# A change to a kernel

A Trainium2 kernel in Tile for eight cores. Each change is traced through the code before it is run; then its result is given, and at the end why.

## The inputs

From the reference program:

~~~python
kernel_name = 'mk_seq_postln_d1_jaxref_r8_450cb3'
_drawn_inputs = setup_float32
def setup_float32(seed: int=0):
    np.random.seed(seed)
    _w = jnp.asarray
    def _L0_attn_setup():
        import jax, jax.numpy as jnp
        import numpy as np
        import math
        EMBED_DIM = 128
        NUM_HEADS = 16
        HEAD_DIM = EMBED_DIM // NUM_HEADS
        key = jax.random.key(0)
        ks = jax.random.split(key, 5)
        B, S, D = (2, 256, EMBED_DIM)
        s = 1.0 / math.sqrt(D)
        x = jax.random.normal(ks[0], (B, S, D), dtype=jnp.float32)
        W_qkv = jax.random.normal(ks[1], (3 * D, D), dtype=jnp.float32) * s
        b_qkv = jax.random.normal(ks[2], (3 * D,), dtype=jnp.float32) * 0.01
        W_out = jax.random.normal(ks[3], (D, D), dtype=jnp.float32) * s
        b_out = jax.random.normal(ks[4], (D,), dtype=jnp.float32) * 0.01
        return {'x': x, 'W_qkv': W_qkv, 'b_qkv': b_qkv, 'W_out': W_out, 'b_out': b_out}
    _L0_attn_in = _L0_attn_setup()
    def _L0_ffn_setup():
        import jax, jax.numpy as jnp
        import numpy as np
        TOP_K = 8
        key = jax.random.key(0)
        ks = jax.random.split(key, 6)
        B, S, D, F, E = (2, 128, 128, 64, 64)
        x = jax.random.normal(ks[0], (B, S, D), dtype=jnp.float32)
        centroids = jax.random.normal(ks[1], (E, D), dtype=jnp.float32) * 0.05
        expert_biases = jnp.zeros((E,), dtype=jnp.float32)
        Ws_up = jax.random.normal(ks[2], (D, F), dtype=jnp.float32) / np.sqrt(D)
        Ws_down = jax.random.normal(ks[3], (F, D), dtype=jnp.float32) / np.sqrt(F)
        W_up = jax.random.normal(ks[4], (E, D, F), dtype=jnp.float32) / np.sqrt(D)
        W_down = jax.random.normal(ks[5], (E, F, D), dtype=jnp.float32) / np.sqrt(F)
        return {'x': x, 'centroids': centroids, 'expert_biases': expert_biases, 'Ws_up': Ws_up, 'Ws_down': Ws_down, 'W_up': W_up, 'W_down': W_down}
    _L0_ffn_in = _L0_ffn_setup()
    _d = {'L0_attn_x': _L0_attn_in['x'], 'L0_attn_W_qkv': _L0_attn_in['W_qkv'], 'L0_attn_b_qkv': _L0_attn_in['b_qkv'], 'L0_attn_W_out': _L0_attn_in['W_out'], 'L0_attn_b_out': _L0_attn_in['b_out'], 'L0_ffn_centroids': _L0_ffn_in['centroids'], 'L0_ffn_expert_biases': _L0_ffn_in['expert_biases'], 'L0_ffn_Ws_up': _L0_ffn_in['Ws_up'], 'L0_ffn_Ws_down': _L0_ffn_in['Ws_down'], 'L0_ffn_W_up': _L0_ffn_in['W_up'], 'L0_ffn_W_down': _L0_ffn_in['W_down']}
    _x0 = _d['L0_attn_x']
    _d['L0_attn_x'] = jax.random.normal(jax.random.fold_in(jax.random.key(0), 1), (4, 1024, 128), dtype=_x0.dtype)
    del _x0
    return _d
def setup_float32(seed=0):
    import zlib
    import numpy as np
    out = dict(_drawn_inputs(seed))
    spreads = {'L0_ffn_expert_biases': (0.0, 0.1)}
    factors = {}
    for name, (base, spread) in spreads.items():
        noise = np.random.default_rng([zlib.crc32(name.encode()), seed]).standard_normal(out[name].shape)
        drawn = base * np.exp(spread * noise) if base else spread * noise
        out[name] = jnp.asarray(drawn.astype(out[name].dtype))
    for name, factor in factors.items():
        out[name] = (out[name] * factor).astype(out[name].dtype)
    return out
def setup_inputs():
    return {k: jnp.asarray(v).astype(jnp.bfloat16) for k, v in setup_float32(0).items()}
~~~

## The kernel

This version passes the check below. Parts that the changes do not touch are left out, as marked.

~~~python
from collections import deque
from itertools import chain
import numpy as np
import ml_dtypes
import concourse.bass as bass
import concourse.tile as tile
from concourse import mybir
from concourse.masks import make_identity
BF = mybir.dt.bfloat16
F32 = mybir.dt.float32
ACTF = mybir.ActivationFunctionType
ALU = mybir.AluOpType
AX = mybir.AxisListType
ET = mybir.EngineType
S = 1024
H = 16
E = 64
NQ = 512
GROUPS = [(0, 256), (256, 128), (384, 128)]
NA = 384
MOE_ORDER = {ET.PE, ET.Activation, ET.DVE}
KD = 9
KF = 32
RT8 = float(np.sqrt(8.0))
SHIFT = 40.0
SMAX = 96.0
RDEN_HI = float(np.exp(8.0 + SHIFT))
DEN_HI = float(np.exp(80.0))
DIST = [(SMAX + 8.0 + 24.0) * 2.0 ** (0.5 * h) for h in range(H)]
NB = 6
TORD = (3, 2, 1, 0)
def input_shard_spec():
    return {"L0_attn_x": (("core_a", "core_b"), None, None)}
def _bf(a):
    return np.asarray(a, dtype=np.float32).astype(ml_dtypes.bfloat16)
def _tables():
# ... lines 37 to 62 left out
    pt = np.zeros((8, 128, 256), np.float32)
# ... lines 64 to 68 left out
    return ct, _bf(tabs), _bf(mask), _bf(pt)
def _segments(q0, q1, hp):
    segs = []
    dist = max(DIST[hp], DIST[hp + 1])
# ... lines 73 to 85 left out
    units, cur, used = [], [], 0
# ... lines 87 to 99 left out
def kernel(tc, ins, outs):
# ... lines 101 to 110 left out
    slope_d = nc.inline_tensor(
        np.concatenate([np.tile(slopes[None, :], (128, 1)), ((rows >= 0) & (rows < KD)).astype(np.float32)], axis=1), name="slope_tab"
# ... lines 113 to 116 left out
    cw_d = [nc.dram_tensor(f"cw_scratch{g}", [2, 32, n], BF) for g, (_, n) in enumerate(GROUPS[:-1])]
# ... lines 118 to 123 left out
    ):
        def st(shape, dt, name):
            return cst.tile(shape, dt, name=name)
        xs = st([128, 8, 128], BF, "xs")
        pt = st([128, 256], BF, "pt")
        wq = st([128, 3, 128], BF, "wq")
        idb = st([128, 128], BF, "idb")
# ... lines 131 to 135 left out
        wo = st([128, 128], BF, "wo")
        bvc = st([128, 1], BF, "bvc")
        boutb = st([128, 128], BF, "boutb")
        cen = st([64, 128], BF, "cen")
# ... lines 140 to 168 left out
        wpad = st([128, 2, 4, 128], BF, "wpad")
# ... lines 170 to 174 left out
        vaug = st([128, 8, H, 32], BF, "vaug")
# ... lines 176 to 193 left out
        idf = st([128, 128], F32, "idf")
        pf = st([128, 128], F32, "pf")
        cvec = st([128, 3, 4], F32, "cvec")
        xT = st([128, S], BF, "xT")
        qT = st([128, 2, 4, NQ], BF, "qT")
        kT = st([128, 4, S], BF, "kT")
        wvo = st([128, 2, 128], BF, "wvo")
# ... lines 201 to 206 left out
        cenT = st([128, 64], F32, "cenT")
        biasb = st([128, 128], F32, "biasb")
        cwb = [st([128, 32, n], BF, f"cwb{g}") for g, (_, n) in enumerate(GROUPS[:-1])]
        at = [st([128, n // 128, H, 8], BF, f"at{g}") for g, (_, n) in enumerate(GROUPS)]
        osb_all = st([128, 4, NQ], F32, "osb")
        osb = [osb_all[:, :, c0:c0 + n] for c0, n in GROUPS]
        def s_tile(name):
            return psS.tile([128, 2, 512], F32, name=name, tag="S")
        sus = []
        for g, (c0, n) in enumerate(GROUPS):
# ... lines 217 to 224 left out
        for i, (g, t, us, _, _) in enumerate(sus):
# ... lines 226 to 228 left out
        def scores(i):
            g, t, us, _, _ = sus[i]
            tiles = []
            work = [[], []]
            for hh in range(2):
                if us[hh] is None:
                    tiles.append(None)
                    continue
                sp = s_tile("sp")
                tiles.append(sp)
                for kb, a, b, kind, off in us[hh][0]:
                    for e in range(2):
                        work[hh].append((sp[:, e, off:off + b - a], 32 * (2 * hh + e), kb, a, b, kind))
            for j in range(0, max(len(w) for w in work), 2):
                for hh in range(2):
                    for o, r0, kb, a, b, kind in work[hh][j:j + 2]:
                        kk = KD if kind == "d" else KF
                        nc.tensor.matmul(
                            o, lhsT=kT[r0:r0 + kk, t, kb * 128:(kb + 1) * 128],
                            rhs=qT[r0:r0 + kk, 1 if kind == "m" else 0, t, a:b],
                            start=True, stop=True,
                        )
            return tiles
        def exps(i, tiles):
            g, t, us, _, _ = sus[i]
            ps = []
            for hh in range(2):
                if us[hh] is None:
                    ps.append(None)
                    continue
                unit, used = us[hh]
                p = wk.tile([128, 2, 512], BF, name="p", tag="p", bufs=8)
                nc.scalar.activation(p[:, :, 0:used], tiles[hh][:, :, 0:used], ACTF.Exp, scale=float(1.0 / RT8))
                ps.append(p)
            return ps
        def masks(i, ps):
            g, t, us, _, _ = sus[i]
            for hh in range(2):
                if us[hh] is None:
                    continue
                hp = 4 * t + 2 * hh
                p = ps[hh]
                for kb, a, b, kind, off in us[hh][0]:
                    if kind == "d":
                        m0 = a - 128 * kb
                        nc.vector.tensor_mul(
                            p[:, :, off:off + b - a], p[:, :, off:off + b - a], mask[:, hp:hp + 2, m0:m0 + b - a]
                        )
        def exact_attention():
            dist = wk.tile([128, 1920], F32, name="dist", tag="dist", bufs=1)
            nc.sync.dma_start(out=dist[:], in_=dist_d[:, :])
            slope = wk.tile([128, H + 4], F32, name="slope", tag="slope", bufs=1)
            nc.sync.dma_start(out=slope[:], in_=slope_d[:, :])
            osx = wk.tile([32, H, 128], F32, name="osx", tag="osx", bufs=1)
            with tc.For_i(0, 4) as jj:
                with tc.For_i(0, 4) as t, tc.For_i(0, 4) as gi:
                    qm = wk.tile([128, 128], BF, name="xqm", tag="xqm", bufs=1)
# ... lines 286 to 289 left out
                    vt = wk.tile([128, 8, 32], BF, name="xvt", tag="xvt", bufs=1)
# ... lines 291 to 297 left out
                    sb = wk.tile([128, 2, 512], F32, name="xsb", tag="xsb", bufs=1)
# ... lines 299 to 302 left out
                    mx = wk.tile([128, 1], F32, name="xmx", tag="xmx")
                    nc.vector.tensor_reduce(mx[:], sb[:].rearrange("p a n -> p (a n)"), axis=AX.X, op=ALU.max)
                    nc.vector.tensor_scalar(mx[:], mx[:], -1.0 / RT8, None, op0=ALU.mult)
                    p = wk.tile([128, 2, 512], BF, name="p", tag="p", bufs=8)
                    nc.scalar.activation(p[:], sb[:], ACTF.Exp, bias=mx[:], scale=1.0 / RT8)
                    tp = psS.tile([128, 8, 128], BF, name="xtp", tag="S")
# ... lines 309 to 311 left out
                    p2 = wk.tile([128, 8, 128], BF, name="p", tag="p", bufs=8)
                    nc.vector.tensor_copy(p2[:], tp[:])
                    o = psO.tile([32, 128], F32, name="xo", tag="O")
# ... lines 315 to 331 left out
        def norm_out(dn, j0, nt):
            stats = wk.tile([128, nt, 6], F32, name="stats2", tag="stats2")
            mv = wk.tile([128, nt, 2], F32, name="mv2", tag="mv2")
            for j in range(nt):
                nc.vector.bn_stats(stats[:, j, :], dn[:, j, :])
                nc.vector.bn_aggr(mv[:, j, :], stats[:, j, :])
            rstd = rstd_of(mv, nt)
            yield
            for j in range(nt):
                nc.vector.tensor_scalar(
                    res[:, j0 + j, :], dn[:, j, :], mv[:, j, 0:1], rstd[:, j:j + 1], op0=ALU.subtract, op1=ALU.mult
                )
# ... lines 344 to 347 left out
        def shared(g0, c0, n, shs=None):
            sh = s_tile("sh")[0:64, 0, 0:n]
            nc.tensor.matmul(sh, lhsT=wsu[:], rhs=x1b[:, c0:c0 + n], start=True, stop=True)
            if shs is None:
                shs = wk.tile([64, n], BF, name=f"shs{g0}", tag=f"shs{g0}", bufs=1)
            nc.scalar.activation(shs[:], sh, ACTF.Silu)
            return shs
        def up(k, hs=None):
            g, u = mu[k]
            c0, n = GROUPS[g]
            npu = 1024 // n
            uv = s_tile("up")[:].rearrange("p a b -> p (a b)").rearrange("p (i n) -> p i n", n=n)
            for i in range(npu):
                pr = u * npu + i
                nc.tensor.matmul(
                    uv[:, i, :], lhsT=wu[:, 2 * pr:2 * pr + 2, :].rearrange("p e f -> p (e f)"),
                    rhs=x1b[:, c0:c0 + n], start=True, stop=True,
                )
            if hs is None:
                hs = wk.tile([128, npu, n], BF, name="hs", tag="hs", bufs=5)
            nc.scalar.activation(hs[:], uv, ACTF.Silu)
            return hs
# ... lines 370 to 383 left out
        def gate(k, hs, gs=None, bv=None):
            g, u = mu[k]
            c0, n = GROUPS[g]
            npu = 1024 // n
            if gs is None:
                gs = wk.tile([128, npu, n], BF, name="gs", tag="gs", bufs=4)
            if g < len(cwb):
                nc.vector.tensor_mul(gs[:], hs[:], cwb[g][:, u * npu:(u + 1) * npu, :])
            else:
                nc.vector.tensor_mul(gs[:], hs[:], bv)
            return gs
# ... lines 395 to 446 left out
        with tc.manual_schedule(engines={ET.PE, ET.Activation, ET.DVE}):
            nc.scalar.activation(warm[:], warm[:], ACTF.Exp)
            wu0 = s_tile("wu0")
            def warm_up(k):
                for _ in range(k):
                    nc.tensor.matmul(wu0[:, 0, :], lhsT=zero[:, 0:128], rhs=zero[:], start=True, stop=True)
            warm_up(6)
            wT = psM.tile([128, 3, 128], BF, name="wT", tag="M")
# ... lines 455 to 463 left out
            for half in range(2):
# ... lines 465 to 474 left out
                if half == 0:
                    for c in range(2):
                        nc.vector.tensor_copy(
                            xT[:, 256 * c:256 * c + 256].rearrange("d (p b) -> d b p", b=4),
                            xps[0].rearrange("d (b p) -> d b p", b=4)[:, :, 64 * c:64 * c + 64],
                        )
                    bp = psO.tile([128, 4, 2], F32, name="bp", tag="O")
                    for t in range(4):
                        nc.tensor.matmul(bp[:, t, :], lhsT=idpad[:, t, :], rhs=bcol[:], start=True, stop=True)
                    for w, a in ((0, 1), (1, 0), (2, 0)):
                        nc.vector.tensor_add(cvec[:, w, :], ctab[:, w, :], bp[:, :, a])
                    k0 = s_tile("k0")
                    for c in (0, 256):
                        nc.tensor.matmul(k0[:, 0, c:c + 256], lhsT=wpad[:, 1, TORD[0], :], rhs=xT[:, c:c + 256], start=True, stop=True)
                        nc.tensor.matmul(k0[:, 1, c:c + 256], lhsT=wpad[:, 0, TORD[0], :], rhs=xT[:, c:c + 256], start=True, stop=True)
            for _ in range(2):
                nc.tensor.matmul(xpt[:, 1, :], lhsT=zero[:, 0:128], rhs=zero[:], start=True, stop=True)
            nc.scalar.copy(
                xT[:, 512:1024].rearrange("d (p b) -> d b p", b=4), xps[1].rearrange("d (b p) -> d b p", b=4)
            )
            def evac_k(t, ps, c0, a, b):
                nc.vector.scalar_tensor_tensor(
                    kT[:, t, c0 + a:c0 + b], ps[:, a:b], cvec[:, 0, t:t + 1], tabs[:, c0 + a:c0 + b], op0=ALU.add, op1=ALU.add
                )
            def proj_k(t, c0, ps):
                nc.tensor.matmul(ps, lhsT=wpad[:, 1, t, :], rhs=xT[:, c0:c0 + 512], start=True, stop=True)
                evac_k(t, ps, c0, 0, 512)
            def evac_q(t, ps, w, a, b):
                nc.vector.scalar_tensor_tensor(
                    qT[:, w, t, a:b], ps[:, a:b], cvec[:, 1 + w, t:t + 1], tabs[:, S + a:S + b],
                    op0=ALU.add, op1=ALU.add if w == 0 else ALU.subtract,
                )
            def proj_v(half, ps):
                for j in range(4):
                    kb = half * 4 + j
                    nc.tensor.matmul(
                        ps[:, j * 128:(j + 1) * 128], lhsT=xT[:, kb * 128:(kb + 1) * 128], rhs=wvo[:, 0, :], start=True, stop=True
                    )
                nc.vector.tensor_copy(
                    vaug[:, half * 4:half * 4 + 4, :, 0:8], ps.rearrange("p (b h m) -> p b h m", b=4, m=8)
                )
            q0 = k0[:, 1, :]
            evac_k(TORD[0], k0[:, 0, :], 0, 0, 256)
            for w in range(2):
                evac_q(TORD[0], q0, w, 0, 256)
            tiles = scores(0)
            evac_k(TORD[0], k0[:, 0, :], 0, 256, 512)
            m1 = psM.tile([128, 512], F32, name="m1", tag="M")
            proj_v(0, m1[:])
            for w in range(2):
                evac_q(TORD[0], q0, w, 256, 512)
            def fill_setup():
                ps = psM.tile([128, 512], F32, name="f", tag="M")
                proj_k(TORD[0], 512, ps[:])
                nc.vector.tensor_copy(idf[:], idb[:])
                yield 0.8
                ps = psM.tile([128, 512], F32, name="f", tag="M")
                proj_v(1, ps[:])
                yield 0.81
                for t in TORD[1:]:
                    ps = psM.tile([128, 512], F32, name="f", tag="M")
                    proj_k(t, 0, ps[:])
                    yield 0.82
                    ps = psM.tile([128, 512], F32, name="f", tag="M")
                    nc.tensor.matmul(ps[:], lhsT=wpad[:, 0, t, :], rhs=xT[:, 0:512], start=True, stop=True)
                    for w in range(2):
                        evac_q(t, ps[:], w, 0, 512)
                    yield 1.6
                    ps = psM.tile([128, 512], F32, name="f", tag="M")
                    proj_k(t, 512, ps[:])
                    yield 0.83
                for t in range(2):
                    nc.gpsimd.tensor_mul(sqq[:, t, :], qT[:, 0, t, :], qT[:, 0, t, :])
                    nc.gpsimd.tensor_mul(sqk[:, t, :], kT[:, t, :], kT[:, t, :])
                nc.vector.tensor_add(pf[:], pt[:, 0:128], pt[:, 128:256])
                nc.gpsimd.tensor_copy(sel[:], idb[0:64, 0:64].unsqueeze(2).broadcast_to([64, E, 64]))
                ps = psM.tile([128, 128], BF, name="f", tag="M")
                nc.tensor.transpose(ps[:], wo[:], idb[:])
                nc.vector.tensor_copy(wvo[:, 1, :], ps[:])
                bvr = wk.tile([128, 128], BF, name="bvr", tag="bvr")
                nc.vector.tensor_copy(bvr[:], bvc[:].broadcast_to([128, 128]))
                yield 1.2
                ps = psM.tile([128, 128], F32, name="f", tag="M")
                nc.tensor.matmul(ps[:], lhsT=bvr[:], rhs=wvo[:, 1, :], start=True, stop=True)
                nc.vector.tensor_add(biasb[:], ps[:], boutb[:])
                yield 0.8
                ps = psM.tile([128, 64], BF, name="f", tag="M")
                nc.tensor.transpose(ps[:], cen[:], idb[0:64, 0:64])
                nc.vector.tensor_copy(cenT[:], ps[:])
                yield 0.8
            def guard():
                onesb = tabs[:, S + NQ:].rearrange("p (t h) -> p t h", t=2)
                top = wk.tile([NB, 4], F32, name="gtop", tag="gtop")
                for i, sq in enumerate((sqq, sqk[:, :, 0:512], sqk[:, :, 512:1024])):
                    ps = psM.tile([NB, 512], F32, name="f", tag="M")
                    for t in range(2):
                        nc.tensor.matmul(ps[:], lhsT=onesb[:, t, :], rhs=sq[:, t, :], start=t == 0, stop=t == 1)
                    nc.vector.tensor_reduce(top[:, i:i + 1], ps[:], axis=AX.X, op=ALU.max)
                    yield 1.1
                nc.vector.tensor_max(top[:, 1:2], top[:, 1:2], top[:, 2:3])
                nc.vector.tensor_mul(top[:, 3:4], top[:, 0:1], top[:, 1:2])
                nc.vector.tensor_scalar(okn[:], top[:, 3:4], 8.0 * SMAX * SMAX, None, op0=ALU.is_le)
                yield 1.1
                ps = psM.tile([1, 1], F32, name="f", tag="M")
                nc.tensor.matmul(ps[:], lhsT=okn[:], rhs=onev[0:NB], start=True, stop=True)
                nc.vector.tensor_scalar(lim[:, 0:64], ps[:].broadcast_to([1, 64]), float(NB), DEN_HI, op0=ALU.is_equal, op1=ALU.mult)
                yield 1.1
            def check():
                ps = s_tile("f")[0:1, 0, 0:128]
                nc.tensor.matmul(ps, lhsT=onef[:], rhs=dens[:].rearrange("p w j h o -> p (w j h o)"), start=True, stop=True)
                yield
                junk = wk.tile([1, 128], F32, name="junk", tag="junk", bufs=1)
                nc.vector.scalar_tensor_tensor(
                    junk[:], ps, 1.0, lim[:], op0=ALU.mult, op1=ALU.is_le, accum_out=flagi[:]
                )
            def norm_t(g, ta, tb, check_it=False):
                nt = GROUPS[g][1] // 128
                m = tb - ta
                ot = psM.tile([128, nt, m, 128], F32, name="ot", tag="M")
                for t in range(ta, tb):
                    for j in range(nt):
                        nc.tensor.transpose(ot[:, j, t - ta, :], osb[g][:, t, j * 128:(j + 1) * 128], idf[:])
                ov = ot[:].rearrange("p j t (g m) -> p j (t g) m", m=32)
                j0 = GROUPS[g][0] // 128
                rden = dens[:, 1, j0:j0 + nt, 4 * ta:4 * tb, :]
                nc.vector.reciprocal(rden, ov[:, :, :, 8:9])
                nc.vector.tensor_copy(dens[:, 0, j0:j0 + nt, 4 * ta:4 * tb, :], ov[:, :, :, 8:9])
                chk = check() if check_it else iter(())
                next(chk, None)
                nc.vector.tensor_mul(
                    at[g][:, :, 4 * ta:4 * tb, :], ov[:, :, :, 0:8], rden.broadcast_to([128, nt, 4 * m, 8])
                )
                next(chk, None)
            def norm_step(g, t):
                norm_t(g, t, 4)
                yield 1.7
            def pre_post(g):
                nt = GROUPS[g][1] // 128
                norm_t(g, 0, {0: 2, 1: 4, 2: 1}[g], g == 2)
                yield (1.7 if nt == 2 else 1.1)
                aT = psM.tile([128, nt, 128], BF, name="aT", tag="M")
                for j in range(nt):
                    nc.tensor.transpose(aT[:, j, :], at[g][:, j].rearrange("p h m -> p (h m)"), idb[:])
                attT = attT2 if g == 2 else wk.tile([128, nt, 128], BF, name="attT", tag="attT")
                nc.vector.tensor_copy(attT[:], aT[:])
                return attT
            def fill_post(g):
                c0, n = GROUPS[g]
# ... lines 623 to 626 left out
                else:
                    attT = yield from pre_post(g)
                    yield 0.8
                z = psM.tile([128, nt, 128], F32, name="z", tag="M")
                for j in range(nt):
                    jj = j0 + j
                    nc.tensor.matmul(z[:, j, :], lhsT=xT[:, 128 * jj:128 * jj + 128], rhs=idb[:], start=True, stop=False)
                    nc.tensor.matmul(z[:, j, :], lhsT=attT[:, j, :], rhs=wvo[:, 1, :], start=False, stop=True)
                zsb = wk.tile([128, nt, 128], F32, name="zsb", tag="zsb")
                nc.vector.tensor_add(zsb[:], z[:], biasb[:].unsqueeze(1).broadcast_to([128, nt, 128]))
                stats = wk.tile([128, nt, 6], F32, name="stats", tag="stats")
                mv = wk.tile([128, nt, 2], F32, name="mv", tag="mv")
# ... lines 639 to 642 left out
                yield (2.4 if nt == 2 else 1.6)
# ... lines 644 to 647 left out
                yield (0.8 if nt == 2 else 0.5)
                xt = psM.tile([128, nt, 128], F32, name="xt", tag="M")
                for j in range(nt):
                    nc.tensor.transpose(xt[:, j, :], x1[:, j0 + j, :], pf[:])
                nc.vector.tensor_copy(x1T[:, c0:c0 + n], xt[:].rearrange("p j q -> p (j q)"))
                nc.vector.tensor_copy(x1b[:, c0:c0 + n], x1T[:, c0:c0 + n])
                yield 1.0
                af = psM.tile([128, nt, E], F32, name="af", tag="M")
                for j in range(nt):
                    nc.tensor.matmul(
                        af[:, j, :], lhsT=x1T[:, c0 + j * 128:c0 + (j + 1) * 128], rhs=cenT[:], start=True, stop=True
                    )
                sg = wk.tile([128, nt, E], F32, name="sg", tag="sg")
                nc.scalar.activation(sg[:], af[:], ACTF.Tanh, scale=0.5)
                bi = wk.tile([128, nt, E], F32, name="bi", tag="bi")
                nc.vector.tensor_add(bi[:], af[:], ebias[:].unsqueeze(1).broadcast_to([128, nt, E]))
                top = wk.tile([128, nt, 8], F32, name="top", tag="top")
                rep = wk.tile([128, nt, E], F32, name="rep", tag="rep")
# ... lines 666 to 670 left out
                msk = wk.tile([128, nt, E], F32, name="msk", tag="msk")
                nc.vector.tensor_tensor(msk[:], rep[:], bi[:], op=ALU.not_equal)
                yield 1.2
                w2 = wk.tile([128, nt, E], F32, name="w2", tag="w2")
                nc.vector.tensor_scalar(sg[:], sg[:], 0.5, 0.5, op0=ALU.mult, op1=ALU.add)
                nc.vector.tensor_mul(w2[:], sg[:], msk[:])
                sm = wk.tile([128, nt, 1], F32, name="sm", tag="sm")
# ... lines 678 to 680 left out
                cw = wk.tile([128, nt, E], BF, name="cw", tag="cw")
                nc.vector.tensor_mul(cw[:], w2[:], sm[:].broadcast_to([128, nt, E]))
                yield (2.6 if nt == 2 else 2.0)
                cT = psM.tile([64, nt, 128], BF, name="cT", tag="M")
                for j in range(nt):
                    nc.tensor.transpose(cT[:, j, :], cw[:, j, :], idb[:])
                nc.vector.tensor_copy(cwT[:, c0:c0 + n], cT[:].rearrange("p j q -> p (j q)"))
                if g == 0:
                    spread(g)
                yield 0.6
            def spread(g):
                    c0, n = GROUPS[g]
                    nc.sync.dma_start(out=cw_d[g][:, :, :].rearrange("two i n -> i two n"), in_=cwT[:, c0:c0 + n])
                    for e2 in range(2):
                        nc.sync.dma_start(
                            out=cwb[g][64 * e2:64 * e2 + 64].rearrange("p i n -> p (i n)"),
                            in_=cw_d[g][e2].rearrange("i n -> (i n)").unsqueeze(0).partition_broadcast(64),
                        )
            def rstd_of(mv, nt):
                vpe = wk.tile([128, nt], F32, name="vpe", tag="vpe")
                nc.vector.tensor_scalar(vpe[:], mv[:, :, 1], 1e-5, None, op0=ALU.add)
                rstd = wk.tile([128, nt], F32, name="rstd", tag="rstd")
                nc.gpsimd.tensor_tensor(rstd[:], vpe[:], nhalf[:, 0:nt], op=ALU.pow)
                return rstd
            fills = deque([fill_setup()])
            background = guard()
            def fill_step():
                while fills:
                    d = next(fills[0], None)
                    if d is not None:
                        return d
                    fills.popleft()
                return 0.0
            def add_fill(gen):
                fills.append(gen)
            pend = deque()
            def retire():
                i, ps = pend.popleft()
                pvs(i, ps)
                g, t, _, _, lst = sus[i]
                if lst and (g, t) == (0, 2):
                    return norm_step(g, t)
                if lst and t == TORD[-1] and g < 2:
                    return fill_post(g)
                return iter(())
            oacc["bank"] = psO.tile([128, 2, 256], F32, name="o", tag="O")
            oacc["turn"] = 0
            oacc[0] = oacc["bank"][:, 1, :]
            clock = 0.0
            ready = [0.0, 20.0]
            def keep_busy(cols):
                while cols > 0:
                    n = oacc[0].shape[1]
                    nc.tensor.matmul(
                        oacc[0], lhsT=zero[:, 0:128], rhs=xT[:, 0:n], start="live" not in oacc, stop=True, skip_group_check=True
                    )
                    cols -= n
            def slot(now):
                if fills and ready[0] <= now:
                    ready[0] = now + fill_step()
                    return True
                if ready[1] <= now:
                    d = next(background, None)
                    ready[1] = now + (d or 0.0)
                    return d is not None
                return False
            for i in range(len(sus)):
                span = sum(0.17 + u[1] / 700.0 for u in sus[i][2] if u is not None)
                ps = exps(i, tiles)
                if len(pend) == 2:
                    add_fill(retire())
                done = slot(clock)
                if i + 1 < len(sus):
                    tiles = scores(i + 1)
                if not done or span > 1.2:
                    done = slot(clock + 0.5 * span) or done
                used = sum(u[1] for u in sus[i][2] if u is not None)
                keep_busy(1100.0 * span - used - (200 if done and i > 4 else 0) + (768 if i < 5 else 0))
                masks(i, ps)
                pend.append((i, ps))
                clock += span
            for _ in background:
                pass
            retire()
            fill_step()
            keep_busy(512)
            norm_t(2, 1, 4)
            retire()
            keep_busy(256)
            fill_step()
            ahead = [up(0)]
            while fills:
                fill_step()
# ... lines 774 to 786 left out
        with tc.manual_schedule(engines=MOE_ORDER):
            spread(1)
            def fill_out(g):
                c0, n = GROUPS[g]
                ds = wk.tile([128, n], F32, name="dsa", tag="dsa", bufs=2)
                nc.vector.tensor_add(ds[:], dn_a[0][:, c0:c0 + n], x1T[:, c0:c0 + n])
                yield
                dt = s_tile("dta")[:, 0, 0:n].rearrange("p (j d) -> p j d", d=128)
                for j in range(n // 128):
                    nc.tensor.transpose(dt[:, j, :], ds[:, j * 128:(j + 1) * 128], idf[:])
                yield from norm_out(dt, c0 // 128, n // 128)
                send(g)
                yield
            def open_b(shs):
                dn = psM.tile([128, 1, 128], F32, name="dnb", tag="M")
                nc.tensor.matmul(dn[:, 0, :], lhsT=pf[:], rhs=x1[:, NA // 128, :], start=True, stop=False, skip_group_check=True)
                nc.tensor.matmul(dn[:, 0, :], lhsT=shs[:], rhs=wsd[:], start=False, stop=False, skip_group_check=True)
                dn_b[0] = dn
            def post_b():
                c0, n = GROUPS[2]
                j = c0 // 128
                z = psM.tile([128, 1, 128], F32, name="z", tag="M")
                nc.tensor.matmul(z[:, 0, :], lhsT=xT[:, 128 * j:128 * j + 128], rhs=idb[:], start=True, stop=False)
                nc.tensor.matmul(z[:, 0, :], lhsT=attT2[:, 0, :], rhs=wvo[:, 1, :], start=False, stop=True)
                zsb = wk.tile([128, 128], F32, name="zsb", tag="zsb")
                nc.vector.tensor_add(zsb[:], z[:, 0, :], biasb[:])
                stats = wk.tile([128, 6], F32, name="stats", tag="stats")
                mv = wk.tile([128, 1, 2], F32, name="mv", tag="mv")
# ... lines 815 to 822 left out
                xt = psM.tile([128, 128], F32, name="xt", tag="M")
# ... lines 824 to 828 left out
                af = psM.tile([128, E], F32, name="af", tag="M")
                nc.tensor.matmul(af[:], lhsT=x1T[:, c0:c0 + n], rhs=cenT[:], start=True, stop=True)
                yield
                bi = wk.tile([128, E], F32, name="bi", tag="bi")
                nc.vector.tensor_add(bi[:], af[:], ebias[:])
                sg = wk.tile([128, E], F32, name="sg", tag="sg")
                nc.scalar.activation(sg[:], af[:], ACTF.Tanh, scale=0.5)
                top = wk.tile([128, 8], F32, name="top", tag="top")
                rep = wk.tile([128, E], F32, name="rep", tag="rep")
                nc.vector.max(top[:], bi[:])
                nc.vector.match_replace(out=rep[:], in_to_replace=top[:], in_values=bi[:], imm_value=-3.0e38)
                msk = wk.tile([128, E], F32, name="msk", tag="msk")
# ... lines 841 to 843 left out
                w2 = wk.tile([128, E], F32, name="w2", tag="w2")
                sm = wk.tile([128, 1], F32, name="sm", tag="sm")
# ... lines 846 to 850 left out
                cw = wk.tile([128, E], BF, name="cw", tag="cw")
                nc.vector.tensor_scalar(cw[:], w2[:], sm[:, 0:1], None, op0=ALU.mult)
                yield
                cT = psM.tile([64, 128], BF, name="cT", tag="M")
# ... lines 855 to 858 left out
            def moe():
# ... lines 860 to 865 left out
                def fill_out_b():
                    yield from norm_out(dn_b[0], NA // 128, 1)
                    send(lastg)
                    yield
                def u():
                    k = nu - left_up[0]
                    if k < nu:
                        hs.append(up(k))
                        left_up[0] -= 1
                def g(bv=None):
                    k = len(gs)
                    gs[k] = gate(k, hs.popleft(), bv=bv)
                def d(k):
                    down(k, gs[k])
                    gr = mu[k][0]
                    left[gr] -= 1
                    if left[gr] == 0:
                        outs_.append(fill_out_b() if gr == lastg else fill_out(gr))
                def p():
                    next(post, None)
                def o():
                    for it in list(outs_):
                        if next(it, 0) == 0:
                            outs_.remove(it)
# ... lines 890 to 893 left out
                dn_a[0] = psO.tile([128, NA], F32, name="dna", tag="O")
# ... lines 895 to 930 left out
            def send(k):
                ev, (c0, n) = every[k], GROUPS[k]
                cc.remote_dma_broadcast_einops(
                    ev[:], res[:].rearrange("p j d -> p (j d)")[:, c0:c0 + n],
                    remote_sem=cc.sems[k], repeat="R p f -> S p R f",
                )
            def store(cc, k):
                ev, (c0, n) = every[k], GROUPS[k]
                cc.wait_inc(cc.sems[k], 16, acquire=[ev[:]])
                for j in range(n // 128):
                    jj = c0 // 128 + j
                    for hf in range(2):
                        dj = jj if hf == 0 else 3 - jj
                        src = ev[:, :, j * 128:(j + 1) * 128].rearrange("p (b hf) d -> p b hf d", hf=2)
                        (nc.sync if hf == 0 else nc.scalar).dma_start(out=o4[:, :, hf, dj, :], in_=src[:, :, hf, :])
# ... lines 946 to 951 left out
~~~

## The check

Each version is built for the chip and then run in the instruction-level simulator with its race detector on. The run must end, and the outputs must be finite and agree with the reference within bounds. A version can fail by a data race, a semaphore race, a deadlock, NaN or inf, wrong values, a read of memory that it has not written, or a refusal by the build. The simulator fills memory that was never written with NaN and refuses most reads of bytes that still belong to an earlier tile. Tile gives a tile its slot at its first write; tiles of one tag take their slots in the order in which the code first writes them, while other ready work may be reordered; a deadlock over slots is found when the kernel is built.

## Change 1, to the kernel above

~~~diff
--- before.py
+++ after.py
@@ -478,15 +478,16 @@
                             xT[:, 256 * c:256 * c + 256].rearrange("d (p b) -> d b p", b=4),
                             xps[0].rearrange("d (b p) -> d b p", b=4)[:, :, 64 * c:64 * c + 64],
                         )
-                    bp = psO.tile([128, 4, 2], F32, name="bp", tag="O")
+                    bp = xpt[:, 1, 0:8].rearrange("p (t a) -> p t a", a=2)
                     for t in range(4):
                         nc.tensor.matmul(bp[:, t, :], lhsT=idpad[:, t, :], rhs=bcol[:], start=True, stop=True)
                     for w, a in ((0, 1), (1, 0), (2, 0)):
                         nc.vector.tensor_add(cvec[:, w, :], ctab[:, w, :], bp[:, :, a])
-                    k0 = s_tile("k0")
+                    k0 = psM.tile([128, 512], F32, name="k0", tag="M")
+                    q0 = psO.tile([128, 512], F32, name="q0", tag="O")
                     for c in (0, 256):
-                        nc.tensor.matmul(k0[:, 0, c:c + 256], lhsT=wpad[:, 1, TORD[0], :], rhs=xT[:, c:c + 256], start=True, stop=True)
-                        nc.tensor.matmul(k0[:, 1, c:c + 256], lhsT=wpad[:, 0, TORD[0], :], rhs=xT[:, c:c + 256], start=True, stop=True)
+                        nc.tensor.matmul(k0[:, c:c + 256], lhsT=wpad[:, 1, TORD[0], :], rhs=xT[:, c:c + 256], start=True, stop=True)
+                        nc.tensor.matmul(q0[:, c:c + 256], lhsT=wpad[:, 0, TORD[0], :], rhs=xT[:, c:c + 256], start=True, stop=True)
             for _ in range(2):
                 nc.tensor.matmul(xpt[:, 1, :], lhsT=zero[:, 0:128], rhs=zero[:], start=True, stop=True)
             nc.scalar.copy(
@@ -504,64 +505,76 @@
                     qT[:, w, t, a:b], ps[:, a:b], cvec[:, 1 + w, t:t + 1], tabs[:, S + a:S + b],
                     op0=ALU.add, op1=ALU.add if w == 0 else ALU.subtract,
                 )
-            def proj_v(half, ps):
+            def evac_v(half, ps):
+                nc.vector.tensor_copy(
+                    vaug[:, half * 4:half * 4 + 4, :, 0:8], ps.rearrange("p (b h m) -> p b h m", b=4, m=8)
+                )
+            def proj_v(half, ps, late=False):
                 for j in range(4):
                     kb = half * 4 + j
                     nc.tensor.matmul(
                         ps[:, j * 128:(j + 1) * 128], lhsT=xT[:, kb * 128:(kb + 1) * 128], rhs=wvo[:, 0, :], start=True, stop=True
                     )
-                nc.vector.tensor_copy(
-                    vaug[:, half * 4:half * 4 + 4, :, 0:8], ps.rearrange("p (b h m) -> p b h m", b=4, m=8)
-                )
-            q0 = k0[:, 1, :]
-            evac_k(TORD[0], k0[:, 0, :], 0, 0, 256)
+                if not late:
+                    evac_v(half, ps)
+            evac_k(TORD[0], k0[:], 0, 0, 256)
             for w in range(2):
-                evac_q(TORD[0], q0, w, 0, 256)
+                evac_q(TORD[0], q0[:], w, 0, 256)
             tiles = scores(0)
-            evac_k(TORD[0], k0[:, 0, :], 0, 256, 512)
+            evac_k(TORD[0], k0[:], 0, 256, 512)
             m1 = psM.tile([128, 512], F32, name="m1", tag="M")
             proj_v(0, m1[:])
+            nc.vector.tensor_copy(idf[:], idb[:])
             for w in range(2):
-                evac_q(TORD[0], q0, w, 256, 512)
+                evac_q(TORD[0], q0[:], w, 256, 512)
             def fill_setup():
-                ps = psM.tile([128, 512], F32, name="f", tag="M")
-                proj_k(TORD[0], 512, ps[:])
-                nc.vector.tensor_copy(idf[:], idb[:])
-                yield 0.8
-                ps = psM.tile([128, 512], F32, name="f", tag="M")
-                proj_v(1, ps[:])
-                yield 0.81
-                for t in TORD[1:]:
+                def k_step(t, c0):
                     ps = psM.tile([128, 512], F32, name="f", tag="M")
-                    proj_k(t, 0, ps[:])
-                    yield 0.82
+                    nc.tensor.matmul(ps[:], lhsT=wpad[:, 1, t, :], rhs=xT[:, c0:c0 + 512], start=True, stop=True)
+                    yield
+                    evac_k(t, ps[:], c0, 0, 512)
+                    yield
+                def q_step(t):
                     ps = psM.tile([128, 512], F32, name="f", tag="M")
                     nc.tensor.matmul(ps[:], lhsT=wpad[:, 0, t, :], rhs=xT[:, 0:512], start=True, stop=True)
+                    yield
                     for w in range(2):
                         evac_q(t, ps[:], w, 0, 512)
-                    yield 1.6
+                    yield
+                def v_step():
                     ps = psM.tile([128, 512], F32, name="f", tag="M")
-                    proj_k(t, 512, ps[:])
-                    yield 0.83
+                    proj_v(1, ps[:], True)
+                    yield
+                    evac_v(1, ps[:])
+                    yield
+                yield from k_step(TORD[0], 512)
+                yield from k_step(TORD[1], 0)
+                yield from q_step(TORD[1])
+                yield from v_step()
+                yield from k_step(TORD[1], 512)
+                for t in TORD[2:]:
+                    yield from k_step(t, 0)
+                    yield from q_step(t)
+                    yield from k_step(t, 512)
                 for t in range(2):
                     nc.gpsimd.tensor_mul(sqq[:, t, :], qT[:, 0, t, :], qT[:, 0, t, :])
                     nc.gpsimd.tensor_mul(sqk[:, t, :], kT[:, t, :], kT[:, t, :])
-                nc.vector.tensor_add(pf[:], pt[:, 0:128], pt[:, 128:256])
                 nc.gpsimd.tensor_copy(sel[:], idb[0:64, 0:64].unsqueeze(2).broadcast_to([64, E, 64]))
-                ps = psM.tile([128, 128], BF, name="f", tag="M")
-                nc.tensor.transpose(ps[:], wo[:], idb[:])
-                nc.vector.tensor_copy(wvo[:, 1, :], ps[:])
+                ps = psM.tile([128, 256], BF, name="f", tag="M")
+                nc.tensor.transpose(ps[:, 0:128], wo[:], idb[:])
+                nc.tensor.transpose(ps[:, 128:192], cen[:], idb[0:64, 0:64])
+                yield
+                nc.vector.tensor_copy(wvo[:, 1, :], ps[:, 0:128])
+                nc.vector.tensor_copy(cenT[:], ps[:, 128:192])
                 bvr = wk.tile([128, 128], BF, name="bvr", tag="bvr")
                 nc.vector.tensor_copy(bvr[:], bvc[:].broadcast_to([128, 128]))
-                yield 1.2
+                yield
                 ps = psM.tile([128, 128], F32, name="f", tag="M")
                 nc.tensor.matmul(ps[:], lhsT=bvr[:], rhs=wvo[:, 1, :], start=True, stop=True)
+                yield
+                nc.vector.tensor_add(pf[:], pt[:, 0:128], pt[:, 128:256])
                 nc.vector.tensor_add(biasb[:], ps[:], boutb[:])
-                yield 0.8
-                ps = psM.tile([128, 64], BF, name="f", tag="M")
-                nc.tensor.transpose(ps[:], cen[:], idb[0:64, 0:64])
-                nc.vector.tensor_copy(cenT[:], ps[:])
-                yield 0.8
+                yield
             def guard():
                 onesb = tabs[:, S + NQ:].rearrange("p (t h) -> p t h", t=2)
                 top = wk.tile([NB, 4], F32, name="gtop", tag="gtop")
@@ -569,16 +582,19 @@
                     ps = psM.tile([NB, 512], F32, name="f", tag="M")
                     for t in range(2):
                         nc.tensor.matmul(ps[:], lhsT=onesb[:, t, :], rhs=sq[:, t, :], start=t == 0, stop=t == 1)
+                    yield
                     nc.vector.tensor_reduce(top[:, i:i + 1], ps[:], axis=AX.X, op=ALU.max)
-                    yield 1.1
+                    if i < 2:
+                        yield
                 nc.vector.tensor_max(top[:, 1:2], top[:, 1:2], top[:, 2:3])
                 nc.vector.tensor_mul(top[:, 3:4], top[:, 0:1], top[:, 1:2])
                 nc.vector.tensor_scalar(okn[:], top[:, 3:4], 8.0 * SMAX * SMAX, None, op0=ALU.is_le)
-                yield 1.1
+                yield
                 ps = psM.tile([1, 1], F32, name="f", tag="M")
                 nc.tensor.matmul(ps[:], lhsT=okn[:], rhs=onev[0:NB], start=True, stop=True)
+                yield
                 nc.vector.tensor_scalar(lim[:, 0:64], ps[:].broadcast_to([1, 64]), float(NB), DEN_HI, op0=ALU.is_equal, op1=ALU.mult)
-                yield 1.1
+                yield
             def check():
                 ps = s_tile("f")[0:1, 0, 0:128]
                 nc.tensor.matmul(ps, lhsT=onef[:], rhs=dens[:].rearrange("p w j h o -> p (w j h o)"), start=True, stop=True)
@@ -587,13 +603,14 @@
                 nc.vector.scalar_tensor_tensor(
                     junk[:], ps, 1.0, lim[:], op0=ALU.mult, op1=ALU.is_le, accum_out=flagi[:]
                 )
-            def norm_t(g, ta, tb, check_it=False):
+            def norm_g(g, ta, tb, check_it=False):
                 nt = GROUPS[g][1] // 128
                 m = tb - ta
                 ot = psM.tile([128, nt, m, 128], F32, name="ot", tag="M")
                 for t in range(ta, tb):
                     for j in range(nt):
                         nc.tensor.transpose(ot[:, j, t - ta, :], osb[g][:, t, j * 128:(j + 1) * 128], idf[:])
+                yield
                 ov = ot[:].rearrange("p j t (g m) -> p j (t g) m", m=32)
                 j0 = GROUPS[g][0] // 128
                 rden = dens[:, 1, j0:j0 + nt, 4 * ta:4 * tb, :]
@@ -605,16 +622,20 @@
                     at[g][:, :, 4 * ta:4 * tb, :], ov[:, :, :, 0:8], rden.broadcast_to([128, nt, 4 * m, 8])
                 )
                 next(chk, None)
+            def norm_t(*a):
+                for _ in norm_g(*a):
+                    pass
             def norm_step(g, t):
-                norm_t(g, t, 4)
-                yield 1.7
+                yield from norm_g(g, t, 4)
+                yield
             def pre_post(g):
                 nt = GROUPS[g][1] // 128
-                norm_t(g, 0, {0: 2, 1: 4, 2: 1}[g], g == 2)
-                yield (1.7 if nt == 2 else 1.1)
+                yield from norm_g(g, 0, {0: 2, 1: 4, 2: 1}[g], g == 2)
+                yield
                 aT = psM.tile([128, nt, 128], BF, name="aT", tag="M")
                 for j in range(nt):
                     nc.tensor.transpose(aT[:, j, :], at[g][:, j].rearrange("p h m -> p (h m)"), idb[:])
+                yield
                 attT = attT2 if g == 2 else wk.tile([128, nt, 128], BF, name="attT", tag="attT")
                 nc.vector.tensor_copy(attT[:], aT[:])
                 return attT
@@ -626,12 +647,13 @@
                     attT = attT2
                 else:
                     attT = yield from pre_post(g)
-                    yield 0.8
+                    yield
                 z = psM.tile([128, nt, 128], F32, name="z", tag="M")
                 for j in range(nt):
                     jj = j0 + j
                     nc.tensor.matmul(z[:, j, :], lhsT=xT[:, 128 * jj:128 * jj + 128], rhs=idb[:], start=True, stop=False)
                     nc.tensor.matmul(z[:, j, :], lhsT=attT[:, j, :], rhs=wvo[:, 1, :], start=False, stop=True)
+                yield
                 zsb = wk.tile([128, nt, 128], F32, name="zsb", tag="zsb")
                 nc.vector.tensor_add(zsb[:], z[:], biasb[:].unsqueeze(1).broadcast_to([128, nt, 128]))
                 stats = wk.tile([128, nt, 6], F32, name="stats", tag="stats")
@@ -640,23 +662,26 @@
                     nc.vector.bn_stats(stats[:, j, :], zsb[:, j, :])
                     nc.vector.bn_aggr(mv[:, j, :], stats[:, j, :])
                 rstd = rstd_of(mv, nt)
-                yield (2.4 if nt == 2 else 1.6)
+                yield
+                yield
                 for j in range(nt):
                     nc.vector.tensor_scalar(
                         x1[:, j0 + j, :], zsb[:, j, :], mv[:, j, 0:1], rstd[:, j:j + 1], op0=ALU.subtract, op1=ALU.mult
                     )
-                yield (0.8 if nt == 2 else 0.5)
+                yield
                 xt = psM.tile([128, nt, 128], F32, name="xt", tag="M")
                 for j in range(nt):
                     nc.tensor.transpose(xt[:, j, :], x1[:, j0 + j, :], pf[:])
+                yield
                 nc.vector.tensor_copy(x1T[:, c0:c0 + n], xt[:].rearrange("p j q -> p (j q)"))
                 nc.vector.tensor_copy(x1b[:, c0:c0 + n], x1T[:, c0:c0 + n])
-                yield 1.0
+                yield
                 af = psM.tile([128, nt, E], F32, name="af", tag="M")
                 for j in range(nt):
                     nc.tensor.matmul(
                         af[:, j, :], lhsT=x1T[:, c0 + j * 128:c0 + (j + 1) * 128], rhs=cenT[:], start=True, stop=True
                     )
+                yield
                 sg = wk.tile([128, nt, E], F32, name="sg", tag="sg")
                 nc.scalar.activation(sg[:], af[:], ACTF.Tanh, scale=0.5)
                 bi = wk.tile([128, nt, E], F32, name="bi", tag="bi")
@@ -670,7 +695,8 @@
                     )
                 msk = wk.tile([128, nt, E], F32, name="msk", tag="msk")
                 nc.vector.tensor_tensor(msk[:], rep[:], bi[:], op=ALU.not_equal)
-                yield 1.2
+                yield
+                yield
                 w2 = wk.tile([128, nt, E], F32, name="w2", tag="w2")
                 nc.vector.tensor_scalar(sg[:], sg[:], 0.5, 0.5, op0=ALU.mult, op1=ALU.add)
                 nc.vector.tensor_mul(w2[:], sg[:], msk[:])
@@ -680,14 +706,15 @@
                 nc.vector.reciprocal(sm[:], sm[:])
                 cw = wk.tile([128, nt, E], BF, name="cw", tag="cw")
                 nc.vector.tensor_mul(cw[:], w2[:], sm[:].broadcast_to([128, nt, E]))
-                yield (2.6 if nt == 2 else 2.0)
+                yield
                 cT = psM.tile([64, nt, 128], BF, name="cT", tag="M")
                 for j in range(nt):
                     nc.tensor.transpose(cT[:, j, :], cw[:, j, :], idb[:])
+                yield
                 nc.vector.tensor_copy(cwT[:, c0:c0 + n], cT[:].rearrange("p j q -> p (j q)"))
                 if g == 0:
                     spread(g)
-                yield 0.6
+                yield
             def spread(g):
                     c0, n = GROUPS[g]
                     nc.sync.dma_start(out=cw_d[g][:, :, :].rearrange("two i n -> i two n"), in_=cwT[:, c0:c0 + n])
@@ -702,15 +729,15 @@
                 rstd = wk.tile([128, nt], F32, name="rstd", tag="rstd")
                 nc.gpsimd.tensor_tensor(rstd[:], vpe[:], nhalf[:, 0:nt], op=ALU.pow)
                 return rstd
-            fills = deque([fill_setup()])
-            background = guard()
+            fills = deque([fill_setup(), guard()])
             def fill_step():
                 while fills:
-                    d = next(fills[0], None)
-                    if d is not None:
-                        return d
-                    fills.popleft()
-                return 0.0
+                    try:
+                        next(fills[0])
+                        return True
+                    except StopIteration:
+                        fills.popleft()
+                return False
             def add_fill(gen):
                 fills.append(gen)
             pend = deque()
@@ -726,8 +753,6 @@
             oacc["bank"] = psO.tile([128, 2, 256], F32, name="o", tag="O")
             oacc["turn"] = 0
             oacc[0] = oacc["bank"][:, 1, :]
-            clock = 0.0
-            ready = [0.0, 20.0]
             def keep_busy(cols):
                 while cols > 0:
                     n = oacc[0].shape[1]
@@ -735,42 +760,35 @@
                         oacc[0], lhsT=zero[:, 0:128], rhs=xT[:, 0:n], start="live" not in oacc, stop=True, skip_group_check=True
                     )
                     cols -= n
-            def slot(now):
-                if fills and ready[0] <= now:
-                    ready[0] = now + fill_step()
-                    return True
-                if ready[1] <= now:
-                    d = next(background, None)
-                    ready[1] = now + (d or 0.0)
-                    return d is not None
-                return False
             for i in range(len(sus)):
-                span = sum(0.17 + u[1] / 700.0 for u in sus[i][2] if u is not None)
+                used = [u[1] for u in sus[i][2] if u is not None]
+                span = sum(0.05 + u / 600.0 for u in used)
+                light = i >= 13
                 ps = exps(i, tiles)
+                if light:
+                    fill_step()
+                    fill_step()
                 if len(pend) == 2:
                     add_fill(retire())
-                done = slot(clock)
+                fill_step()
+                keep_busy(1000.0 * span - sum(used) - (200 if light else 512))
                 if i + 1 < len(sus):
                     tiles = scores(i + 1)
-                if not done or span > 1.2:
-                    done = slot(clock + 0.5 * span) or done
-                used = sum(u[1] for u in sus[i][2] if u is not None)
-                keep_busy(1100.0 * span - used - (200 if done and i > 4 else 0) + (768 if i < 5 else 0))
+                fill_step()
                 masks(i, ps)
                 pend.append((i, ps))
-                clock += span
-            for _ in background:
-                pass
+            retire()
+            add_fill(norm_step(2, 1))
+            fill_step()
+            keep_busy(512)
+            fill_step()
             retire()
             fill_step()
-            keep_busy(512)
-            norm_t(2, 1, 4)
-            retire()
             keep_busy(256)
             fill_step()
             ahead = [up(0)]
-            while fills:
-                fill_step()
+            while fill_step():
+                pass
             ahead.append(up(1))
             for _ in pre_post(2):
                 pass
~~~

### Trace

1. Hunks in order.
 - `bp` moves from its own "O" tile to `xpt[:, 1, 0:8]`. `k0` moves from an S tile to a one-bank "M" tile, and `q0` becomes a one-bank "O" tile.
 - `proj_v` splits off `evac_v`. `idf` is written before the loop.
 - `fill_setup` is cut into matmul and evacuation halves and reordered. `cen` and `wo` transposes share one BF tile of 256 columns. `pf` moves to the end.
 - `guard` is halved likewise and queued behind `fill_setup`.
 - `norm_t` becomes generator `norm_g`. `pre_post` and `fill_post` gain yields.
 - `fill_step`, the main loop and the tail lose the clock.

2. `bp` in `xpt`. Does the view overlap data still needed? The unchanged line `nc.tensor.matmul(xpt[:, 1, :], lhsT=zero...)` runs before `nc.scalar.copy(... xps[1] ...)` in the passing code. It overwrites all 512 columns of that half with zeros, so `xps[1]` cannot live there. It also shows that the half takes matmul output of 512 columns, which on trn2 is fp32 and one bank. Eight fp32 columns viewed as (4, 2) give the old shape. The four `bp` matmuls write disjoint column pairs with `start=True`; clearing bits leaves data alone, as the Trainium skill's PSUM page states. The three `tensor_add` reads of `bp` are traced before the two zero matmuls. Each DVE instruction has one PSUM input. The lines that place `xpt` and `xps` are left out.

3. `k0` and `q0`. Each is [128, 512] F32, 2048 bytes, exactly a bank, and each matmul writes 256 columns. All 512 columns are written before `evac_k(..., 0, 256)` and `evac_q`. The two tiles hold separate banks, so a DVE read of one need not meet a PE write of the other.

4. Slot order. M: `k0`'s last reader, `evac_k(TORD[0], k0[:], 0, 256, 512)`, precedes `proj_v(0, m1[:])`. O: the last `evac_q` on `q0` precedes the first write to `oacc["bank"]`, in `keep_busy` or `pvs`. Even a single slot would therefore serve these pairs. S loses one tile, and `xpt`'s last read is the ACT copy traced before `scores(0)`. Any "M" tile in the unseen half-loop lines cannot be judged.

5. Does a yield between write and read let M tiles pile up? `fill_step` advances only `fills[0]`, so a later generator starts only after the earlier one ends. Inside one generator each PSUM tile is evacuated before the next is first written: `k_step` then `q_step`, `ot` then `aT` then `z` then `xt`. Between steps the loop allocates only S tiles in `scores`; `up` is S too. At most one M fill tile is open at a time. No slot cycle.

6. Does each score unit find its `kT` and `qT`? Iteration i<13 gives one half-step before `scores(i+1)` and one after. Pairs finish as follows: k(3,512) in iteration 0, k(2,0) in 1, q(2) in 2, v in 3, k(2,512) in 4, k(1,0) in 5, q(1) in 6, k(1,512) in 7, k(0,0) in 8, q(0) in 9, k(0,512) in 10.

7. Demand. `_segments` is partly left out, but group 0 has 256 queries and a unit holds 512 columns, so a full set of eight key blocks takes four units. `scores(0)` is traced when only columns 0:256 of `kT` exist, which fits blocks 0 and 1; unit 1 then fits 2 and 3, evacuated before the loop.
 - Unit 2 (block 4) is traced in iteration 1, after k(3,512).
 - Unit 4 (t=2) is traced in iteration 3, after q(2) in 2.
 - Unit 6 is traced in iteration 5, after k(2,512) in 4.
 - Unit 8 (t=1) is traced in iteration 7, after q(1) in 6; unit 10 in iteration 9.
 - Unit 12 (t=0) is traced in iteration 11, after k(0,512) in 10.

 `DIST` for heads 4 and 5 reaches 512 and 724, and for 6 and 7 passes 1024, so t=1 keeps about four units. The one narrow place is unit 1: the old code finished k(3,512) before `scores(1)`, the new one only its matmul. That matters only if unit 1 reaches block 4, which the printed order does not suggest.

8. V. `pvs(2)`, the first to need blocks 4 to 7, runs at iteration 4, when `pend` holds 2 and 3. `evac_v(1, ...)` is the second half-step of iteration 3, which comes earlier. It closes with nothing to spare.

9. Setup's remainder. Steps 23 to 26 fall in iterations 11 and 12. The BF tile takes columns 0:128 and 128:192, aligned even runs, and each copy reads what was written. `wvo[:, 1, :]` precedes the bias matmul; `sqq` and `sqk` use Pool on SBUF only and follow all q and k evacuations. `pf` and `biasb` come before any `fill_post`, which queues later. `idf` is written before any transpose that uses it.

10. Guard's eight half-steps run in order: `top[:, 2:3]` is reduced, and the code then falls straight into `tensor_max`. `lim[:, 0:64]` is written before any `check`, since FIFO order and `while fill_step(): pass` drain it first. The second half of `lim` is outside the diff.

11. `keep_busy` still follows `retire()` in the same iteration, so it sees the same `oacc` state. At i=0 with 1024 used columns: span 1.807, then 1807 − 1024 − 512 = 271, two 256-column matmuls. A negative count runs none.

12. Tail. `norm_step(2, 1)` is queued after the next-to-last `retire()`, the point where `norm_t(2, 1, 4)` used to be legal. It is completed before `pre_post(2)`, whose `check` reads all of `dens`. `up(0)` needs `x1b` of its group: `fill_post(0)` has about 16 steps at four per light iteration, starting near iteration 16, so it ends well before the loop does. `spread(1)` comes after the drain. The lines after `ahead` are partly left out.

13. No fault was found. The riskiest access is the early read of `kT` and `vaug`. Step 8 is closed by `yield from v_step()` standing fourth in the queue; unit 1 rests on block order in unseen lines. The forecast is a pass.

Verdict before the run: it passes the check (chance of passing: 85 in 100).

### Result

The version passed the check.

## Why change 1 passed

A near version deadlocked:

~~~text
concourse.bass_interp.DeadlockException: Deadlock detected!
Tile ot_1590 (needed by I-1591, InstMatmult from kernel.py::611) is waiting for a slot of tag 'M' of pool 'psM' (bufs=1); all of that tag's slots are held by cT_1588.
If the tiles on a line above must be live at the same time, raise bufs= for their tag or give some of them another tag.
Core 0, ins I-1592, InstMatmult from kernel.py::611 deadlocked waiting for instruction I-1591, InstMatmult from kernel.py::611 to start in instruction I-1592
Core 0, ins I-1593, InstMatmult from kernel.py::611 deadlocked waiting for instruction I-1591, InstMatmult from kernel.py::611 to start in instruction I-1593
[cut]
~~~

From that version to this one (the hunks that bear on the fault; 6 others are left out):

~~~diff
--- before.py
+++ after.py
@@ -759,21 +762,25 @@
                     cols -= n
             for i in range(len(sus)):
-                span = sum(0.17 + u[1] / 700.0 for u in sus[i][2] if u is not None)
+                used = [u[1] for u in sus[i][2] if u is not None]
+                span = sum(0.05 + u / 600.0 for u in used)
+                light = i >= 13
                 ps = exps(i, tiles)
+                if light:
+                    fill_step()
+                    fill_step()
                 if len(pend) == 2:
                     add_fill(retire())
                 fill_step()
+                keep_busy(1000.0 * span - sum(used) - (200 if light else 512))
                 if i + 1 < len(sus):
                     tiles = scores(i + 1)
                 fill_step()
-                used = sum(u[1] for u in sus[i][2] if u is not None)
-                keep_busy(1100.0 * span - used - 200 + (512 if i < 3 else 0))
                 masks(i, ps)
                 pend.append((i, ps))
             retire()
+            add_fill(norm_step(2, 1))
             fill_step()
             keep_busy(512)
             fill_step()
-            norm_t(2, 1, 4)
             retire()
             fill_step()
~~~

The easiest place to break was the tail. `fill_post` now yields between `nc.tensor.transpose(cT[:, j, :], ...)` and the copy to `cwT`, so a suspended generator can hold the M slot. The message gives `psM` as bufs=1.

The near version called `norm_t(2, 1, 4)` directly after a `fill_step()`. That call ran `norm_g` to its end and needed `ot` at once. Its message says `ot_1590` waits while `cT_1588` holds the slot. I-1591, I-1592 and I-1593 match the three transposes of t = 1 to 3 with nt = 1. The only instruction that could free `cT` is the copy, which is traced after `ot`, in a later `fill_step()`. The holder is likely `fill_post(1)`: one id, 1589, lies between the two tiles.

Here `add_fill(norm_step(2, 1))` puts `ot` behind any generator still in `fills`, and the extra `fill_step()` calls of the light iterations have finished `fill_post(1)` before it. `next(fills[0])` would finish a suspended generator's M tile first, and `while fill_step(): pass` drains whatever is left before `pre_post(2)` takes an M tile.

The rule comes from the code and the message: with one slot and the written order fixed by `tc.manual_schedule`, a tile's last read must not stand on its engine behind an instruction that needs the next tile. The original kernel called `norm_t` safely because no yield in its fill generators or in `guard` separated the write of an M tile from its evacuation.

On a chip. No chip run of this version is shown, and a pass in the simulator leaves that open.

The trace in hindsight. Step 5 decided it: only `fills[0]` advances and each M tile is evacuated before the next is written. Step 12 noted that the tail call was queued, but not that a direct call can collide with a suspended `cT`; step 13 ranked `kT` and `vaug` above it.

Step 7 is false in "for 6 and 7 passes 1024": `DIST[6]` is 128 · 8 = 1024 exactly, and of the two only head 7, about 1448, exceeds it. The verdict does not rest on it.

Step 5 is too wide in two places. Between steps `exps` also takes `p` tiles from `wk`, and with `check_it` the S tile of `check` is written while `ot` is still to be read. Neither tile has tag M, so what the step says of M tiles holds.

Steps 2 and 4 (placement of `xpt` and `xps`), 7 (unit counts) and 12 ("starting near iteration 16") rest on left-out lines. The pass settles, for this program, unit 1's reach in the simulator and the slot order when the kernel is built.

To carry over. When generators are split between a PSUM write and its evacuation, check every direct call outside the queue that takes a tile of the same single-slot tag while a generator may be suspended.
